# A change to a kernel

A Trainium2 kernel in Tile for eight cores. Each change is traced through the code before it is run; then its result is given, and at the end why.

## The inputs

From the reference program:

~~~python
kernel_name = 'mk_recurrent_d1_jaxref_r2_9564ea'
_drawn_inputs = setup_float32
def setup_float32(seed: int=0):
    np.random.seed(seed)
    _w = jnp.asarray
    def _L0_attn_setup():
        import jax, jax.numpy as jnp
        import numpy as np
        D_MODEL = 1024
        N_HEADS = 16
        HEAD_DIM = D_MODEL // N_HEADS
        SCALE = HEAD_DIM ** (-0.5)
        key = jax.random.key(0)
        ks = jax.random.split(key, 9)
        B, L, D = (4, 2048, D_MODEL)
        s = 1.0 / np.sqrt(D)
        inp = {'x': jax.random.normal(ks[0], (B, L, D), dtype=jnp.float32)}
        inp['Wq'] = jax.random.normal(ks[1], (D, D), dtype=jnp.float32) * s
        inp['bq'] = jnp.zeros((D,), dtype=jnp.float32)
        inp['Wk'] = jax.random.normal(ks[2], (D, D), dtype=jnp.float32) * s
        inp['bk'] = jnp.zeros((D,), dtype=jnp.float32)
        inp['Wv'] = jax.random.normal(ks[3], (D, D), dtype=jnp.float32) * s
        inp['bv'] = jnp.zeros((D,), dtype=jnp.float32)
        inp['Wo'] = jax.random.normal(ks[4], (D, D), dtype=jnp.float32) * s
        inp['bo'] = jnp.zeros((D,), dtype=jnp.float32)
        return inp
    _L0_attn_in = _L0_attn_setup()
    def _L0_ffn_setup():
        import jax, jax.numpy as jnp
        import numpy as np
        E = 8
        K = 2
        CAP = 256
        H = 1024
        F = 4096
        key = jax.random.key(0)
        ks = jax.random.split(key, 6)
        inp = {'hidden_states': jax.random.normal(ks[0], (2, 512, H), jnp.float32), 'router_w': jax.random.normal(ks[1], (E, H), jnp.float32) * (0.01 / np.sqrt(H)), 'w1': jax.random.normal(ks[2], (F, H), jnp.float32) * (1.0 / np.sqrt(H)), 'b1': jax.random.normal(ks[3], (F,), jnp.float32) * 0.01, 'w2': jax.random.normal(ks[4], (H, F), jnp.float32) * (1.0 / np.sqrt(F)), 'b2': jax.random.normal(ks[5], (H,), jnp.float32) * 0.01}
        return inp
    _L0_ffn_in = _L0_ffn_setup()
    _d = {'L0_attn_x': _L0_attn_in['x'], 'L0_attn_Wq': _L0_attn_in['Wq'], 'L0_attn_bq': _L0_attn_in['bq'], 'L0_attn_Wk': _L0_attn_in['Wk'], 'L0_attn_bk': _L0_attn_in['bk'], 'L0_attn_Wv': _L0_attn_in['Wv'], 'L0_attn_bv': _L0_attn_in['bv'], 'L0_attn_Wo': _L0_attn_in['Wo'], 'L0_attn_bo': _L0_attn_in['bo'], 'L0_ffn_router_w': _L0_ffn_in['router_w'], 'L0_ffn_w1': _L0_ffn_in['w1'], 'L0_ffn_b1': _L0_ffn_in['b1'], 'L0_ffn_w2': _L0_ffn_in['w2'], 'L0_ffn_b2': _L0_ffn_in['b2']}
    _x0 = _d['L0_attn_x']
    _d['L0_attn_x'] = jax.random.normal(jax.random.fold_in(jax.random.key(0), 1), (4, 1024, 1024), dtype=_x0.dtype)
    del _x0
    return _d
def setup_float32(seed=0):
    import zlib
    import numpy as np
    out = dict(_drawn_inputs(seed))
    spreads = {'L0_attn_bq': (0.0, 0.432),
     'L0_attn_bk': (0.0, 0.333),
     'L0_attn_bv': (0.0, 0.1),
     'L0_attn_bo': (0.0, 2.0)}
    factors = {'L0_ffn_b1': 8.0, 'L0_ffn_b2': 8.0}
    for name, (base, spread) in spreads.items():
        noise = np.random.default_rng([zlib.crc32(name.encode()), seed]).standard_normal(out[name].shape)
        drawn = base * np.exp(spread * noise) if base else spread * noise
        out[name] = jnp.asarray(drawn.astype(out[name].dtype))
    for name, factor in factors.items():
        out[name] = (out[name] * factor).astype(out[name].dtype)
    return out
def setup_inputs():
    return {k: jnp.asarray(v).astype(jnp.bfloat16) for k, v in setup_float32(0).items()}
~~~

## The kernel

This version passes the check below.

~~~python
import contextlib
import concourse.bass as bass
from concourse import mybir
from concourse.masks import make_identity, make_upper_triangular
ACT = mybir.ActivationFunctionType
ALU = mybir.AluOpType
AX = mybir.AxisListType
BF = mybir.dt.bfloat16
F32 = mybir.dt.float32
U32 = mybir.dt.uint32
I32 = mybir.dt.int32
ALL8 = ("core_a", "core_b", "hbm")
LOW4 = ("core_b", "hbm")
GROUPS = [list(range(8))]
NB = 4
D = 1024
CAP = 256.0
NT = 32
NU = 8
NG = 2
H = 512
W = 256
def input_shard_spec():
    return {
        "L0_attn_Wq": (ALL8, None),
        "L0_attn_Wk": (ALL8, None),
        "L0_attn_Wv": (ALL8, None),
        "L0_attn_Wo": (LOW4, None),
        "L0_attn_bq": (ALL8,),
        "L0_attn_bk": (ALL8,),
        "L0_attn_bv": (ALL8,),
        "L0_attn_bo": (LOW4,),
        "L0_ffn_w1": (ALL8, None),
        "L0_ffn_b1": (ALL8,),
        "L0_ffn_w2": (None, ALL8),
        "L0_ffn_b2": (LOW4,),
    }
def kernel(tc, ins, outs):
    nc = tc.nc
    out = outs[0]
    x = ins["L0_attn_x"]
    xrows = x[:, :, :].rearrange("b l d -> (b l) d")
    xquar = x[:, :, :].rearrange("b l (c d) -> (b l c) d", d=W)
    orows = out[:, :, :].rearrange("b l d -> (b l) d")
    pid_s = nc.sync.partition_id()
    kvd = nc.dram_tensor("kvd", [NB * D, 128], BF)
    TT = nc.vector.tensor_tensor
    TS = nc.vector.tensor_scalar
    STT = nc.vector.scalar_tensor_tensor
    COPY = nc.vector.tensor_copy
    MM = nc.tensor.matmul
    def after(inst, dep):
        tc.add_manual_dep(inst.ins, dep.ins.name, mybir.DependencyInfo(
            mybir.DependencyClass.Sync, mybir.DependencyReason.DATA), reason="pace")
        return inst
    with (
        tc.sbuf_pool(name="const", bufs=1) as cp,
        tc.sbuf_pool(name="big", bufs=1) as bp,
        tc.sbuf_pool(name="work", bufs=2) as wp,
        tc.psum_pool(name="ps", bufs=2) as pp,
        contextlib.ExitStack() as early,
        contextlib.ExitStack() as late,
        tc.manual_schedule(engines={mybir.EngineType.PE, mybir.EngineType.DVE,
                                    mybir.EngineType.Activation, mybir.EngineType.Pool}),
    ):
        ep = early.enter_context(tc.sbuf_pool(name="early", bufs=1))
        pid_v = nc.vector.partition_id()
        rwn = ep.tile([8, D], BF, name="rwn")
        nc.scalar.dma_start(out=rwn[:], in_=ins["L0_ffn_router_w"][:, :])
        wnat = {n: ep.tile([128, D], BF, name="n_" + n) for n in ("Wk", "Wv", "Wq")}
        nc.scalar.dma_start(out=wnat["Wk"][:], in_=ins["L0_attn_Wk"][:, :])
        xs = ep.tile([128, NB, D], BF, name="xs")
        for b in range(NB):
            nc.sync.dma_start(out=xs[:, b, :], in_=x[b, bass.ds(pid_s * 128, 128), :])
        nc.sync.dma_start(out=wnat["Wv"][:], in_=ins["L0_attn_Wv"][:, :])
        bias_b = cp.tile([128, 7], BF, name="bias_b")
        for i, n in enumerate(("bq", "bk", "bv")):
            nc.sync.dma_start(out=bias_b[:, i:i + 1], in_=ins["L0_attn_" + n][:].rearrange("(p o) -> p o", o=1))
        nc.sync.dma_start(
            out=bias_b[:, 3:7], in_=ins["L0_ffn_b1"][:].rearrange("(t p) -> p t", p=128),
            allow_slow_non_contiguous=True)
        w1n = ep.tile([128, 4, D], BF, name="w1n")
        w2n = ep.tile([128, 8, 512], BF, name="w2n")
        won = ep.tile([128, 2, D], BF, name="won")
        bob = cp.tile([128, W], BF, name="bob")
        b2b = cp.tile([128, W], BF, name="b2b")
        ident = cp.tile([128, 128], BF, name="ident")
        make_identity(nc, ident[:])
        ones = cp.tile([128, 128], BF, name="ones")
        nc.vector.memset(ones[:], 1.0)
        triu = ep.tile([128, 128], BF, name="triu")
        make_upper_triangular(nc, triu[:])
        trim = ep.tile([128, 128], BF, name="trim")
        nc.gpsimd.tensor_tensor(out=trim[:], in0=triu[:], in1=ones[:], op=ALU.subtract)
        iota = ep.tile([128, 128], BF, name="iota")
        nc.gpsimd.iota(iota[:], [[1, 128]], base=0, channel_multiplier=0, allow_small_or_imprecise_dtypes=True)
        iota8 = cp.tile([128, 8], F32, name="iota8")
        nc.gpsimd.iota(iota8[:], [[1, 8]], base=0, channel_multiplier=0, allow_small_or_imprecise_dtypes=True)
        iotp = cp.tile([128, 1], F32, name="iotp")
        nc.gpsimd.iota(iotp[:], [[0, 1]], base=0, channel_multiplier=1, allow_small_or_imprecise_dtypes=True)
        iott = ep.tile([128, NT], F32, name="iott")
        nc.gpsimd.iota(iott[:], [[1, NT]], base=0, channel_multiplier=0, allow_small_or_imprecise_dtypes=True)
        iotL = ep.tile([128, 4, 16], BF, name="iotL")
        nc.gpsimd.iota(iotL[:], [[0, 4], [1, 16]], base=1, channel_multiplier=0, allow_small_or_imprecise_dtypes=True)
        iotc = cp.tile([128, 4], F32, name="iotc")
        nc.gpsimd.iota(iotc[:], [[1, 4]], base=0, channel_multiplier=0, allow_small_or_imprecise_dtypes=True)
        mhalf = cp.tile([128, 1], F32, name="mhalf")
        nc.vector.memset(mhalf[:], -0.5)
        onesf = cp.tile([128, H], BF, name="onesf")
        nc.vector.memset(onesf[:], 1.0)
        segm = ep.tile([128, 16, NT], BF, name="segm")
        nc.gpsimd.memset(segm[:], 1.0)
        nc.gpsimd.memset(segm[:, :, 0:1], 0.0)
        def blocks(ap, n=8):
            return [ap[:, k * 128:(k + 1) * 128] for k in range(n)]
        def evac(dst, src, eng):
            if eng == "A":
                return nc.scalar.copy(dst, src)
            if eng == "V":
                return COPY(out=dst, in_=src)
            n = dst.shape[1] // 2
            nc.scalar.copy(dst[:, :n], src[:, :n])
            return COPY(out=dst[:, n:], in_=src[:, n:])
        def transposed(srcs):
            ps = pp.tile([128, 8, 128], BF, name="tps", bufs=2)
            for j, s in enumerate(srcs):
                nc.tensor.transpose(ps[:, j, :], s, ident[:])
            return ps
        def transpose8(dst, srcs, eng):
            return evac(dst, transposed(srcs)[:], eng)
        fillers = []
        def fill(n=1):
            for _ in range(min(n, len(fillers))):
                fillers.pop(0)()
        def ln_part(xt, h, st6=None):
            if st6 is None:
                st6 = wp.tile([128, 2, 6], F32, name="st6")
            nc.vector.bn_stats(out=st6[:, h, :], in_=xt[:, h * 512:(h + 1) * 512])
            return st6
        def ln_stats(xt, stat, rstd, st6=None):
            if st6 is None:
                st6 = ln_part(xt, 0)
            ln_part(xt, 1, st6)
            nc.vector.bn_aggr(out=stat, in_=st6[:])
            TS(out=rstd, in0=stat[:, 1:2], scalar1=1e-5, scalar2=None, op0=ALU.add)
        def ln_rstd(rstd):
            nc.gpsimd.tensor_tensor(out=rstd, in0=rstd, in1=mhalf[:], op=ALU.pow)
        def ln_apply(xt, stat, rstd):
            xn = wp.tile([128, D], BF, name="xn")
            TS(out=xn[:], in0=xt, scalar1=stat[:, 0:1], scalar2=rstd, op0=ALU.subtract, op1=ALU.mult)
            return xn
        def exchange(dst, src, stream, **kw):
            with tc.collective(replica_groups=GROUPS, shared_outs=[dst], shared_ins=[],
                               sems=1, stream=stream) as cc:
                (recv,) = cc.sems
                inc = cc.remote_dma_broadcast_einops(dst, src, remote_sem=recv, **kw)
                return cc.wait_inc(recv, inc, acquire=[dst], acquire_for_writing=[])
        wT = {}
        def make_wT(n, eng):
            wT[n] = cp.tile([128, 8, 128], BF, name="T_" + n)
            return transpose8(wT[n][:], blocks(wnat[n]), eng)
        stat = ep.tile([128, NB, 2], F32, name="stat")
        rstd = ep.tile([128, NB], F32, name="rstd")
        lps = pp.tile([128, NB + 1, 8], F32, name="sm", bufs=1)
        rT = {}
        xnb = {}
        xT = {}
        def raw_T(b, eng):
            rT[b] = ep.tile([128, 8, 128], BF, name="rT", bufs=2)
            transpose8(rT[b][:], blocks(xs[:, b, :]), eng)
        def logits(b):
            for k in range(8):
                MM(lps[:, b, :], lhsT=rT[b][:, k, :], rhs=rwT[:, k, :], start=(k == 0), stop=(k == 7))
        def normalize(b):
            xnb[b] = ln_apply(xs[:, b, :], stat[:, b, :], rstd[:, b:b + 1])
        def xn_T(xn, eng):
            xo = wp.tile([128, 8, 128], BF, name="xo", bufs=4)
            return xo, transpose8(xo[:], blocks(xn), eng)
        def send_x(b, xo):
            xT[b] = bp.tile([128, 8, 8, 128], BF, name=f"xT{b}", tag="xT", bufs=4)
            exchange(xT[b][:], xo[:], "x", repeat="R p k t -> S p R k t")
        def own_stats(b, st6=None):
            ln_stats(xs[:, b, :], stat[:, b, :], rstd[:, b:b + 1], st6)
        own_stats(0)
        ln_rstd(rstd[:, 0:1])
        part = ln_part(xs[:, 1, :], 0)
        rwT = ep.tile([128, 8, 8], BF, name="rwT")
        rps = pp.tile([128, 8, 8], BF, name="tps", bufs=2)
        for k in range(8):
            nc.tensor.transpose(rps[:, k, :], rwn[:, k * 128:(k + 1) * 128], ident[:8, :8])
        nc.scalar.copy(rwT[:], rps[:])
        raw_T(0, "A")
        for k in range(8):
            MM(lps[:, NB, :], lhsT=ones[:], rhs=rwT[:, k, :], start=(k == 0), stop=(k == 7))
        raw_T(1, "A")
        normalize(0)
        own_stats(1, part)
        xo, _ = xn_T(xnb[0], "V")
        send_x(0, xo)
        logits(0)
        ln_rstd(rstd[:, 1:2])
        own_stats(2)
        raw_T(2, "A")
        logits(1)
        ln_rstd(rstd[:, 2:3])
        own_stats(3)
        raw_T(3, "A")
        logits(2)
        ln_rstd(rstd[:, 3:4])
        normalize(1)
        logits(3)
        lraw = ep.tile([128, NB + 1, 8], F32, name="lraw")
        COPY(out=lraw[:], in_=lps[:])
        lg = ep.tile([128, NB, 8], F32, name="lg")
        top = ep.tile([128, NB, 8], F32, name="top")
        idx = ep.tile([128, NB, 8], U32, name="idx")
        pay = ep.tile([128, NB, 4], F32, name="pay")
        ex4 = ep.tile([128, NB, 8], F32, name="ex4")
        se = ep.tile([128, NB], F32, name="se")
        TT(out=lg[:], in0=lraw[:, NB:NB + 1, :].to_broadcast([128, NB, 8]),
           in1=stat[:, :, 0:1].to_broadcast([128, NB, 8]), op=ALU.mult)
        TT(out=lg[:], in0=lraw[:, 0:NB, :], in1=lg[:], op=ALU.subtract)
        TT(out=lg[:], in0=lg[:], in1=rstd[:].unsqueeze(2).to_broadcast([128, NB, 8]), op=ALU.mult)
        for b in range(NB):
            nc.vector.max(out=top[:, b, :], in_=lg[:, b, :])
        TT(out=ex4[:], in0=top[:], in1=top[:, :, 0:1].to_broadcast([128, NB, 8]), op=ALU.subtract)
        nc.scalar.activation(ex4[:], ex4[:], ACT.Exp)
        xo, _ = xn_T(xnb[1], "A")
        make_wT("Wk", "A")
        make_wT("Wv", "A")
        for b in range(NB):
            nc.vector.max_index(out=idx[:, b, :], in_max=top[:, b, :], in_values=lg[:, b, :])
        COPY(out=pay[:, :, 0:2], in_=idx[:, :, 0:2])
        nc.vector.tensor_reduce(out=se[:], in_=ex4[:], axis=AX.X, op=ALU.add)
        nc.vector.reciprocal(out=se[:], in_=se[:])
        TT(out=pay[:, :, 2:4], in0=ex4[:, :, 0:2], in1=se[:].unsqueeze(2).to_broadcast([128, NB, 2]), op=ALU.mult)
        pall = ep.tile([128, 8, NB, 4], F32, name="pall")
        exchange(pall[:], pay[:], "r", repeat="R p b v -> S p R b v")
        def mine(ap):
            return ap.rearrange("p (b r) -> p b r", r=8)[:, :, bass.ds(pid_v, 1)]
        vals = ep.tile([128, NB, 7], BF, name="vals")
        COPY(out=vals[:, :, 0:1], in_=iotp[:].unsqueeze(1).to_broadcast([128, NB, 1]))
        TS(out=vals[:, :, 1:2], in0=mine(iott[:]), scalar1=1.0, scalar2=None, op0=ALU.add)
        COPY(out=vals[:, :, 3:4], in_=stat[:, :, 0:1])
        COPY(out=vals[:, :, 5:6], in_=rstd[:].unsqueeze(2))
        TT(out=vals[:, :, 4:5], in0=stat[:, :, 0:1], in1=vals[:, :, 3:4], op=ALU.subtract)
        TT(out=vals[:, :, 6:7], in0=rstd[:].unsqueeze(2), in1=vals[:, :, 5:6], op=ALU.subtract)
        send_x(1, xo)
        bias = cp.tile([128, 7], F32, name="bias")
        COPY(out=bias[:], in_=bias_b[:])
        carry = cp.tile([128, NB], F32, name="carry")
        phk = {}
        kvs = {}
        def proj(w, xt, half):
            ps = pp.tile([128, 512], F32, name="mm", bufs=3)
            for k in range(8):
                MM(ps[:], lhsT=wT[w][:, k, :], rhs=xt[:, half * 4:half * 4 + 4, k, :],
                   start=(k == 0), stop=(k == 7))
            return ps
        def phi_act(ps, col):
            ex = wp.tile([128, 512], BF, name="phe")
            nc.scalar.activation(ex[:], ps[:], ACT.Exp, bias=bias[:, col:col + 1])
            re = wp.tile([128, 512], BF, name="phr")
            act = nc.scalar.activation(re[:], ps[:], ACT.Relu, bias=bias[:, col:col + 1])
            return ex, re, act
        def phi_sum(ex, re, tag="ph"):
            ph = wp.tile([128, 512], BF, name=tag)
            STT(out=ph[:], in0=ex[:], scalar=1.0, in1=re[:], op0=ALU.min, op1=ALU.add)
            return ph
        psk = {}
        def k_proj(b, half):
            psk[b, half] = phi_act(proj("Wk", xT[b], half), 1)
            return psk[b, half][2]
        def k_phi(b, half):
            phk[b, half] = phi_sum(*psk[b, half][:2])
        def k_half(b, half):
            k_proj(b, half)
            k_phi(b, half)
        def v_half(b, half):
            v_proj(b, half)
            v_sum(b, half)
        psv = {}
        def v_proj(b, half):
            psv[b, half] = proj("Wv", xT[b], half)
        def v_sum(b, half, between=None):
            kv = ep.tile([128, H], F32, name="kv", bufs=2)
            STT(out=kv[:], in0=psv[b, half][:], scalar=bias[:, 2:3], in1=phk[b, half][:], op0=ALU.add, op1=ALU.mult,
                accum_out=carry[:, b:b + 1] if half == 0 else None)
            kvs[b, half] = ep.tile([128, H], BF, name="kvs", bufs=2)
            if between:
                between()
            nc.vector.tensor_tensor_scan(
                out=kvs[b, half][:], data0=onesf[:], data1=kv[:],
                initial=(0.0 if half == 0 else carry[:, b:b + 1]), op0=ALU.mult, op1=ALU.add)
        def kv_store(b, half):
            ps = pp.tile([128, 4, 128], BF, name="kps", bufs=1)
            for j in range(4):
                nc.tensor.transpose(ps[:, j, :], kvs[b, half][:, j * 128:(j + 1) * 128], ident[:])
            kvt = ep.tile([128, 4, 128], BF, name="kvt", bufs=2)
            nc.scalar.copy(kvt[:], ps[:])
            r0 = b * D + half * H
            nc.sync.dma_start(out=kvd[r0:r0 + H, :].rearrange("(j p) c -> p j c", p=128), in_=kvt[:])
        pe = ep.tile([128, 4, NT], F32, name="pe")
        COPY(out=pe[:].rearrange("p v (b r) -> p v b r", r=8), in_=pall[:].rearrange("p r b v -> p v b r"))
        oh = ep.tile([128, 16, NT], BF, name="oh")
        for j in range(2):
            TT(out=oh[:, j * 8:(j + 1) * 8, :], in0=iota8[:].unsqueeze(2).to_broadcast([128, 8, NT]),
               in1=pe[:, j, :].unsqueeze(1).to_broadcast([128, 8, NT]), op=ALU.is_equal)
        run = ep.tile([128, 16, NT], BF, name="run")
        nc.vector.tensor_tensor_scan(
            out=run[:].rearrange("p a t -> p (a t)"), data0=segm[:].rearrange("p a t -> p (a t)"),
            data1=oh[:].rearrange("p a t -> p (a t)"), initial=0.0, op0=ALU.mult, op1=ALU.add)
        ev1 = k_proj(0, 0)
        for ft in range(4):
            after(nc.sync.dma_start(out=w1n[:, ft, :], in_=ins["L0_ffn_w1"][ft * 128:(ft + 1) * 128, :]), ev1)
        after(nc.sync.dma_start(out=wnat["Wq"][:], in_=ins["L0_attn_Wq"][:, :]), ev1)
        pos = pp.tile([128, 16, NT], F32, name="sm", bufs=1)
        MM(pos[:], lhsT=trim[:], rhs=oh[:], start=True, stop=False)
        MM(pos[:], lhsT=ones[:], rhs=run[:], start=False, stop=False)
        MM(pos[:, 8:16, :], lhsT=ones[:], rhs=run[:, 0:8, NT - 1:NT].to_broadcast([128, 8, NT]),
           start=False, stop=True)
        kp = ep.tile([128, 16, NT], BF, name="kp")
        STT(out=kp[:], in0=pos[:], scalar=CAP, in1=oh[:], op0=ALU.is_le, op1=ALU.mult)
        kj = ep.tile([128, 2, NT], F32, name="kj")
        nc.vector.tensor_reduce(
            out=kj[:], in_=kp[:].rearrange("p (j e) t -> p j t e", j=2), axis=AX.X, op=ALU.add)
        kept = ep.tile([128, NT], BF, name="kept")
        TT(out=kept[:], in0=kj[:, 0, :], in1=kj[:, 1, :], op=ALU.max)
        krun = ep.tile([128, NT], BF, name="krun")
        nc.vector.tensor_tensor_scan(
            out=krun[:], data0=onesf[:, :NT], data1=kept[:], initial=0.0, op0=ALU.mult, op1=ALU.add)
        pj = ep.tile([128, 2, NT], F32, name="pj")
        TT(out=pj[:], in0=kj[:], in1=pe[:, 2:4, :], op=ALU.mult)
        TT(out=vals[:, :, 2:3], in0=mine(pj[:, 0, :]), in1=mine(pj[:, 1, :]), op=ALU.add)
        v_proj(0, 0)
        pk = pp.tile([128, 2, NT], F32, name="sm", bufs=1)
        MM(pk[:, 0, :], lhsT=trim[:], rhs=kept[:], start=True, stop=False)
        MM(pk[:, 0, :], lhsT=ones[:], rhs=krun[:], start=False, stop=True)
        MM(pk[:, 1, :], lhsT=ones[:], rhs=kept[:], start=True, stop=True)
        si = ep.tile([128, 3, NT], I32, name="si")
        STT(out=si[:, 0, :], in0=pk[:, 0, :], scalar=127.0, in1=kept[:], op0=ALU.add, op1=ALU.mult)
        TS(out=si[:, 1, :], in0=si[:, 0, :], scalar1=127, scalar2=None, op0=ALU.bitwise_and)
        TS(out=si[:, 2, :], in0=si[:, 0, :], scalar1=7, scalar2=None, op0=ALU.arith_shift_right)
        hif = ep.tile([128, NB, 1], F32, name="hif")
        COPY(out=hif[:], in_=mine(si[:, 1, :]))
        lof = ep.tile([128, NB, 1], F32, name="lof")
        COPY(out=lof[:], in_=mine(si[:, 2, :]))
        ohl = ep.tile([128, NB, 16], BF, name="ohl")
        TT(out=ohl[:], in0=iotL[:], in1=lof[:].to_broadcast([128, NB, 16]), op=ALU.is_equal)
        rhsB = ep.tile([128, NB, 7, 16], BF, name="rhsB")
        TT(out=rhsB[:], in0=ohl[:].unsqueeze(2).to_broadcast([128, NB, 7, 16]),
           in1=vals[:].unsqueeze(3).to_broadcast([128, NB, 7, 16]), op=ALU.mult)
        ohh = ep.tile([128, NB, 128], BF, name="ohh")
        for b in range(NB):
            TS(out=ohh[:, b, :], in0=iota[:], scalar1=hif[:, b, 0:1], scalar2=None, op0=ALU.is_equal)
        fl = ep.tile([128, 2, NT], F32, name="fl")
        STT(out=fl[:, 0, :], in0=pk[:, 1, :], scalar=0.0, in1=iott[:], op0=ALU.is_gt, op1=ALU.mult)
        TS(out=fl[:, 1, :], in0=pk[:, 1, :], scalar1=128.0, scalar2=64.0, op0=ALU.is_ge, op1=ALU.mult)
        k_proj(0, 1)
        pl = pp.tile([128, 112], F32, name="sm", bufs=1)
        for b in range(NB):
            MM(pl[:], lhsT=ohh[:, b, :], rhs=rhsB[:, b, :, :].rearrange("p v s -> p (v s)"), start=(b == 0), stop=(b == NB - 1))
        slo = ep.tile([128, 112], BF, name="slo")
        ev = COPY(out=slo[:], in_=pl[:])
        for i in range(4):
            after(nc.sync.dma_start(out=w2n[:, 2 * i:2 * i + 2, :], in_=ins["L0_ffn_w2"][i * 256:(i + 1) * 256, :].rearrange(
                "(t p) f -> p t f", p=128)), ev)
        sla = ep.tile([128, 8, 112], BF, name="sla")
        exchange(sla[:], slo[:], "r", repeat="R p v -> S p R v")
        w1T = cp.tile([128, 4, 8, 128], BF, name="w1T")
        w2T = cp.tile([128, 4, D], BF, name="w2T")
        woT = cp.tile([128, 8, W], BF, name="woT")
        def fill_w1(ft):
            fillers.append(lambda: transpose8(w1T[:, ft, :, :], blocks(w1n[:, ft, :]), "AV"[ft % 2]))
        def fill_wo(et):
            fillers.append(lambda: transpose8(woT[:, :, et * 128:(et + 1) * 128], blocks(won[:, et, :]), "V"))
        def fill_w2(hh):
            def go():
                ps = transposed([w2n[:, 2 * hh + j, ft * 128:(ft + 1) * 128] for ft in range(4) for j in range(2)])
                COPY(out=w2T[:, :, hh * 256:(hh + 1) * 256], in_=ps[:].rearrange("p (f j) h -> p f (j h)", j=2))
            fillers.append(go)
        for ft in range(4):
            fill_w1(ft)
        fillers.append(lambda: make_wT("Wq", "A"))
        for hh in range(4):
            fill_w2(hh)
        for et in range(2):
            fill_wo(et)
        k_phi(0, 0)
        v_sum(0, 0)
        normalize(2)
        v_proj(0, 1)
        xo2, _ = xn_T(xnb[2], "A")
        k_proj(1, 0)
        kv_store(0, 0)
        sl = ep.tile([128, 7, 16], F32, name="sl")
        def merge(a, b):
            nc.vector.tensor_reduce(out=sl[:, a:b, :].rearrange("p v s -> p (v s)"),
                                    in_=sla[:, :, a * 16:b * 16].rearrange("p r v -> p v r"), axis=AX.X, op=ALU.add)
        merge(0, 3)
        tokf = ep.tile([128, 16], F32, name="tokf")
        STT(out=tokf[:], in0=sl[:, 1, :], scalar=128.0, in1=sl[:, 0, :], op0=ALU.mult, op1=ALU.add)
        tokc = ep.tile([128, 16], F32, name="tokc")
        TS(out=tokc[:], in0=tokf[:], scalar1=-128.0, scalar2=0.0, op0=ALU.add, op1=ALU.max)
        own = ep.tile([128, NG, 1], U32, name="own")
        COPY(out=own[:], in_=tokc[:].rearrange("p (g r) -> p g r", g=NG)[:, :, bass.ds(pid_v, 1)])
        xg = [ep.tile([128, D], BF, name=f"xg{g}") for g in range(NG)]
        gat = []
        for g in range(NG):
            gat.append(nc.gpsimd.indirect_dma_start(
                out=xg[g][:], out_offset=None, in_=xrows,
                in_offset=bass.IndirectOffsetOnAxis(ap=own[:, g, :], axis=0)))
        merge(3, 7)
        gst2 = ep.tile([128, 2, 16], F32, name="gst2")
        slv = sl[:, 3:7, :].rearrange("p (k h) s -> p k h s", h=2)
        TT(out=gst2[:], in0=slv[:, :, 0, :], in1=slv[:, :, 1, :], op=ALU.add)
        gst = ep.tile([128, 2, NG, 1], F32, name="gst")
        for k in range(2):
            COPY(out=gst[:, k, :, :], in_=gst2[:, k, :].rearrange("p (g r) -> p g r", g=NG)[:, :, bass.ds(pid_v, 1)])
        k_phi(0, 1)
        fill()
        v_proj(1, 0)
        gT = {}
        xng = {}
        def g_apply(g):
            xng[g] = ln_apply(xg[g][:], gst[:, 0, g, :], gst[:, 1, g, :])
        def send_g(g, xo):
            gT[g] = bp.tile([128, 8, 8, 128], BF, name=f"gT{g}", tag="xT", bufs=4)
            exchange(gT[g][:], xo[:], "x", repeat="R p k t -> S p R k t")
        g_apply(0)
        xo, ev = xn_T(xng[0], "V")
        send_g(0, xo)
        after(nc.sync.dma_start(out=won[:], in_=ins["L0_attn_Wo"][:, :].rearrange("(t p) d -> p t d", p=128)), ev)
        after(nc.sync.dma_start(out=bob[:], in_=ins["L0_attn_bo"][:].partition_broadcast(128)), ev)
        after(nc.sync.dma_start(out=b2b[:], in_=ins["L0_ffn_b2"][:].partition_broadcast(128)), ev)
        v_sum(0, 1)
        k_phi(1, 0)
        k_proj(1, 1)
        g_apply(1)
        xog1, _ = xn_T(xng[1], "A")
        v_sum(1, 0)
        kv_store(0, 1)
        fill()
        ix4 = ep.tile([128, 16, 4], F32, name="ix4")
        STT(out=ix4[:], in0=tokc[:].unsqueeze(2).to_broadcast([128, 16, 4]), scalar=4.0,
            in1=iotc[:].unsqueeze(1).to_broadcast([128, 16, 4]), op0=ALU.mult, op1=ALU.add)
        own4 = cp.tile([128, NU, 1], U32, name="own4")
        COPY(out=own4[:], in_=ix4[:].rearrange("p (u a) c -> p u (a c)", u=NU)[:, :, bass.ds(pid_v, 1)])
        hp4 = ep.tile([128, 16, 4], F32, name="hp4")
        TS(out=hp4[:], in0=sl[:, 2, :].unsqueeze(2).to_broadcast([128, 16, 4]),
           scalar1=0.5, scalar2=None, op0=ALU.mult)
        hp = cp.tile([128, NU, 1], F32, name="hp")
        COPY(out=hp[:], in_=hp4[:].rearrange("p (u a) c -> p u (a c)", u=NU)[:, :, bass.ds(pid_v, 1)])
        tok = cp.tile([128, 16], U32, name="tok")
        COPY(out=tok[:], in_=tokc[:])
        toks = cp.tile([128, 16], U32, name="toks")
        tk2 = ep.tile([128, 16], F32, name="tk2")
        TS(out=tk2[:], in0=sl[:, 1, :], scalar1=0.5, scalar2=32768.0, op0=ALU.is_lt, op1=ALU.mult)
        STT(out=toks[:], in0=tokf[:], scalar=-128.0, in1=tk2[:], op0=ALU.add, op1=ALU.add)
        TT(out=fl[:, 1, :], in0=fl[:, 1, :], in1=iott[:], op=ALU.add)
        flm = ep.tile([128, 2], F32, name="flm")
        nc.vector.tensor_reduce(out=flm[:, 0:1], in_=fl[:, 0, :], axis=AX.X, op=ALU.max)
        nc.vector.tensor_reduce(out=flm[:, 1:2], in_=fl[:, 1, :], axis=AX.X, op=ALU.min)
        fli = cp.tile([128, 2], I32, name="fli")
        ev = COPY(out=fli[:], in_=flm[:])
        v_proj(1, 1)
        k_phi(1, 1)
        kv_store(1, 0)
        v_sum(1, 1)
        normalize(3)
        fill(3)
        xo3, _ = xn_T(xnb[3], "A")
        send_x(2, xo2)
        send_x(3, xo3)
        send_g(1, xog1)
        kv_store(1, 1)
        fill(4)
        first = nc.sync.value_load(fli[0:1, 1:2], min_val=0, max_val=127)
        copies = iter(range(NT - 1, -1, -1))
        def copy_tiles(n, dep):
            for t in [t for _, t in zip(range(n), copies)]:
                after(nc.sync.dma_start(
                    out=orows[t * 128:(t + 1) * 128, :], in_=xrows[t * 128:(t + 1) * 128, :], cond=(first <= t)), dep)
        kvg, pq, ctr, hT, s2 = {}, {}, {}, {}, {}
        def gather_kv(g):
            kvg[g] = lp.tile([128, 8, 128], BF, name="kvg", bufs=2)
            for r in range(8):
                nc.gpsimd.indirect_dma_start(
                    out=kvg[g][:, r, :], out_offset=None, in_=kvd[:, :],
                    in_offset=bass.IndirectOffsetOnAxis(ap=tok[:, g * 8 + r:g * 8 + r + 1], axis=0))
        def gather_x(u):
            nc.gpsimd.indirect_dma_start(
                out=xf[:, u, :], out_offset=None, in_=xquar,
                in_offset=bass.IndirectOffsetOnAxis(ap=own4[:, u, :], axis=0))
        def q_proj(g):
            pq[g] = [phi_sum(*phi_act(proj("Wq", gT[g], half), 0)[:2], "pq") for half in range(2)]
        def context(g):
            kps = pp.tile([128, 8, 128], BF, name="tps", bufs=2)
            for r in range(8):
                nc.tensor.transpose(kps[:, r, :], kvg[g][:, r, :], ident[:])
            ctx = lp.tile([128, 2, 4, 4, 128], BF, name="ctx")
            for half in range(2):
                for a in range(2):
                    STT(out=ctx[:, a, 0, 2 * half:2 * half + 2, :], in0=kps[:, half * 4 + a:half * 4 + 4:2, :], scalar=0.125,
                        in1=pq[g][half][:].rearrange("p (i a t) -> p a i t", a=2, t=128)[:, a, :, :],
                        op0=ALU.mult, op1=ALU.mult)
            COPY(out=ctx[:, :, 1, :, :], in_=ctx[:, :, 0, :, :])
            COPY(out=ctx[:, :, 2:4, :, :], in_=ctx[:, :, 0:2, :, :])
            ctr[g] = lp.tile([128, 8, 4, 128], BF, name="ctr", bufs=2)
            exchange(ctr[g][:], ctx[:].rearrange("p a c i t -> p (a c) i t"), "c",
                     rearrange="R p S i t -> S p R i t")
        def ffn1(q, then={}, n=0, fts=range(4)):
            if q > 1 and 0 in fts:
                hT[q] = hT[q - 2]
            for ft in fts:
                ps = pp.tile([128, 512], F32, name="mm", bufs=3)
                for k in range(8):
                    MM(ps[:], lhsT=w1T[:, ft, k, :], rhs=gT[q // 2][:, (q % 2) * 4:(q % 2) * 4 + 4, k, :],
                       start=(k == 0), stop=(k == 7))
                act = nc.scalar.activation(hT[q][:, ft, :], ps[:], ACT.Gelu, bias=bias[:, 3 + ft:4 + ft])
                copy_tiles(n, act)
                then.get(ft, lambda: None)()
        def ffn2(u, then={}, n=0):
            yt = lp.tile([128, 2, 2, H], BF, name="yt", bufs=2)
            for a in range(2):
                t0 = (u % 2) * 256 + a * 128
                for h in range(2):
                    ps = pp.tile([128, 512], F32, name="mm", bufs=3)
                    for ft in range(4):
                        MM(ps[:], lhsT=hT[u // 2][:, ft, t0:t0 + 128], rhs=w2T[:, ft, h * H:h * H + H],
                           start=(ft == 0), stop=(ft == 3))
                    ev = nc.scalar.copy(yt[:, a, h, :], ps[:])
                    copy_tiles(n if h else 0, ev)
                    then.get(2 * a + h, lambda: None)()
            yr[u] = lp.tile([128, 8, W], BF, name="yr", bufs=4)
            exchange(yr[u][:], yt[:].rearrange("p a h (c e) -> p (a h c) e", e=W), "y", rearrange="R p S e -> S p R e")
        def out_proj(u):
            sps = pp.tile([128, W], F32, name="sps", bufs=1)
            for r in range(8):
                MM(sps[:], lhsT=ctr[u // 4][:, r, u % 4, :], rhs=woT[:, r, :], start=(r == 0), stop=(r == 7))
            s2[u] = lp.tile([128, W], F32, name="s2", bufs=4)
            TT(out=s2[u][:], in0=sps[:], in1=bob[:], op=ALU.add)
            TS(out=s2[u][:], in0=s2[u][:], scalar1=hp[:, u, 0:1], scalar2=None, op0=ALU.mult)
        def finish_sum(u):
            y = yr[u]
            fin[u] = lp.tile([128, W], F32, name="f", bufs=6)
            TT(out=y[:, 0:4, :], in0=y[:, 0:4, :], in1=y[:, 4:8, :], op=ALU.add)
            TT(out=y[:, 0:2, :], in0=y[:, 0:2, :], in1=y[:, 2:4, :], op=ALU.add)
            TT(out=fin[u][:], in0=y[:, 0, :], in1=y[:, 1, :], op=ALU.add)
            TT(out=fin[u][:], in0=fin[u][:], in1=b2b[:], op=ALU.add)
        def finish(u):
            f = fin[u]
            th = lp.tile([128, W], F32, name="th", bufs=2)
            nc.scalar.activation(th[:], f[:], ACT.Tanh, scale=hp[:, u, 0:1])
            TT(out=f[:], in0=f[:], in1=s2[u][:], op=ALU.mult)
            STT(out=f[:], in0=th[:], scalar=1.0, in1=f[:], op0=ALU.add, op1=ALU.mult)
            res = lp.tile([128, W], BF, name="res", bufs=2)
            TT(out=res[:], in0=f[:], in1=xf[:, u, :], op=ALU.add)
            og[u] = lp.tile([128, 8, W], BF, name="og", bufs=4)
            exchange(og[u][:], res[:], "o", repeat="R p e -> S p R e")
        def scatter(u):
            for a in range(2):
                sc = nc.gpsimd.indirect_dma_start(
                    out=orows, out_offset=bass.IndirectOffsetOnAxis(
                        ap=toks[:, u * 2 + a:u * 2 + a + 1], axis=0),
                    in_=og[u][:, 4 * a:4 * a + 4, :].rearrange("p c e -> p (c e)"), in_offset=None,
                    bounds_check=NB * D - 1, oob_is_err=False)
                tc.declare_no_dep(sc.ins, group="scatter", reason="distinct rows")
                tc.add_to_no_dep_group("scatter", sc.ins)
        hT[0] = cp.tile([128, 4, H], BF, name="hT0")
        hT[1] = cp.tile([128, 4, H], BF, name="hT1")
        q_proj(0)
        ffn1(0)
        fill()
        k_half(2, 0)
        fill()
        v_half(2, 0)
        ffn1(1, fts=(0, 1))
        kv_store(2, 0)
        last = nc.values_load(fli[0:1, 0:1], min_val=0, max_val=NT - 1,
                              skip_runtime_bounds_check_because="a tile index from a max over 0..31")
        def kv_half(b, half):
            k_half(b, half)
            v_half(b, half)
            kv_store(b, half)
        with tc.If(last >= 20):
            kv_half(2, 1)
            with tc.If(last >= 24):
                kv_half(3, 0)
                with tc.If(last >= 28):
                    kv_half(3, 1)
        early.close()
        lp = late.enter_context(tc.sbuf_pool(name="late", bufs=1, reuse_waits="tile"))
        xf = lp.tile([128, NU, W], BF, name="xf")
        yr, fin, og = {}, {}, {}
        def both(*calls):
            def go():
                for fn, u in calls:
                    fn(u)
            return go
        gather_kv(0)
        gather_kv(1)
        for u in range(NU):
            gather_x(u)
        ffn1(1, n=1, fts=(2, 3))
        ffn2(0, n=1)
        ffn2(1, n=1)
        context(0)
        q_proj(1)
        ffn2(2, {1: both((finish_sum, 0)), 3: both((finish_sum, 1))}, n=1)
        ffn2(3, n=1)
        context(1)
        ffn1(2, {0: both((finish_sum, 2)), 1: both((out_proj, 0)), 2: both((finish_sum, 3), (out_proj, 1), (finish, 0)),
                 3: both((finish, 1))}, n=2)
        ffn2(4, {0: both((out_proj, 2)), 2: both((out_proj, 3), (finish, 2))}, n=2)
        ffn2(5, {0: both((out_proj, 4), (finish, 3)), 2: both((out_proj, 5))}, n=6)
        for u in range(4):
            scatter(u)
        ffn1(3, {0: both((out_proj, 6)), 1: both((out_proj, 7), (finish_sum, 4)), 2: both((finish, 4)),
                 3: both((finish_sum, 5), (finish, 5))})
        ffn2(6)
        scatter(4)
        scatter(5)
        ffn2(7)
        finish_sum(6)
        finish(6)
        finish_sum(7)
        finish(7)
        scatter(6)
        scatter(7)
~~~

## The check

Each version is built for the chip and then run in the instruction-level simulator with its race detector on. The run must end, and the outputs must be finite and agree with the reference within bounds. A version can fail by a data race, a semaphore race, a deadlock, NaN or inf, wrong values, a read of memory that it has not written, or a refusal by the build. The simulator fills memory that was never written with NaN and refuses most reads of bytes that still belong to an earlier tile. Tile gives a tile its slot at its first write; tiles of one tag take their slots in the order in which the code first writes them, while other ready work may be reordered; a deadlock over slots is found when the kernel is built.

## Change 1, to the kernel above

~~~diff
--- before.py
+++ after.py
@@ -371,7 +371,7 @@
         w2T = cp.tile([128, 4, D], BF, name="w2T")
         woT = cp.tile([128, 8, W], BF, name="woT")
         def fill_w1(ft):
-            fillers.append(lambda: transpose8(w1T[:, ft, :, :], blocks(w1n[:, ft, :]), "AV"[ft % 2]))
+            fillers.append(lambda: transpose8(w1T[:, ft, :, :], blocks(w1n[:, ft, :]), "A"))
         def fill_wo(et):
             fillers.append(lambda: transpose8(woT[:, :, et * 128:(et + 1) * 128], blocks(won[:, et, :]), "V"))
         def fill_w2(hh):
@@ -388,11 +388,9 @@
             fill_wo(et)
         k_phi(0, 0)
         v_sum(0, 0)
-        normalize(2)
         v_proj(0, 1)
-        xo2, _ = xn_T(xnb[2], "A")
         k_proj(1, 0)
-        kv_store(0, 0)
+        fill()
         sl = ep.tile([128, 7, 16], F32, name="sl")
         def merge(a, b):
             nc.vector.tensor_reduce(out=sl[:, a:b, :].rearrange("p v s -> p (v s)"),
@@ -417,9 +415,9 @@
         gst = ep.tile([128, 2, NG, 1], F32, name="gst")
         for k in range(2):
             COPY(out=gst[:, k, :, :], in_=gst2[:, k, :].rearrange("p (g r) -> p g r", g=NG)[:, :, bass.ds(pid_v, 1)])
+        v_proj(1, 0)
+        kv_store(0, 0)
         k_phi(0, 1)
-        fill()
-        v_proj(1, 0)
         gT = {}
         xng = {}
         def g_apply(g):
@@ -430,17 +428,24 @@
         g_apply(0)
         xo, ev = xn_T(xng[0], "V")
         send_g(0, xo)
-        after(nc.sync.dma_start(out=won[:], in_=ins["L0_attn_Wo"][:, :].rearrange("(t p) d -> p t d", p=128)), ev)
-        after(nc.sync.dma_start(out=bob[:], in_=ins["L0_attn_bo"][:].partition_broadcast(128)), ev)
-        after(nc.sync.dma_start(out=b2b[:], in_=ins["L0_ffn_b2"][:].partition_broadcast(128)), ev)
         v_sum(0, 1)
         k_phi(1, 0)
         k_proj(1, 1)
+        fill()
         g_apply(1)
+        v_proj(1, 1)
         xog1, _ = xn_T(xng[1], "A")
         v_sum(1, 0)
         kv_store(0, 1)
+        normalize(2)
+        fill(2)
+        xo2, _ = xn_T(xnb[2], "A")
+        send_x(2, xo2)
         fill()
+        k_phi(1, 1)
+        v_sum(1, 1)
+        kv_store(1, 0)
+        send_g(1, xog1)
         ix4 = ep.tile([128, 16, 4], F32, name="ix4")
         STT(out=ix4[:], in0=tokc[:].unsqueeze(2).to_broadcast([128, 16, 4]), scalar=4.0,
             in1=iotc[:].unsqueeze(1).to_broadcast([128, 16, 4]), op0=ALU.mult, op1=ALU.add)
@@ -463,18 +468,6 @@
         nc.vector.tensor_reduce(out=flm[:, 1:2], in_=fl[:, 1, :], axis=AX.X, op=ALU.min)
         fli = cp.tile([128, 2], I32, name="fli")
         ev = COPY(out=fli[:], in_=flm[:])
-        v_proj(1, 1)
-        k_phi(1, 1)
-        kv_store(1, 0)
-        v_sum(1, 1)
-        normalize(3)
-        fill(3)
-        xo3, _ = xn_T(xnb[3], "A")
-        send_x(2, xo2)
-        send_x(3, xo3)
-        send_g(1, xog1)
-        kv_store(1, 1)
-        fill(4)
         first = nc.sync.value_load(fli[0:1, 1:2], min_val=0, max_val=127)
         copies = iter(range(NT - 1, -1, -1))
         def copy_tiles(n, dep):
@@ -509,6 +502,7 @@
             ctr[g] = lp.tile([128, 8, 4, 128], BF, name="ctr", bufs=2)
             exchange(ctr[g][:], ctx[:].rearrange("p a c i t -> p (a c) i t"), "c",
                      rearrange="R p S i t -> S p R i t")
+        acts = {}
         def ffn1(q, then={}, n=0, fts=range(4)):
             if q > 1 and 0 in fts:
                 hT[q] = hT[q - 2]
@@ -518,6 +512,7 @@
                     MM(ps[:], lhsT=w1T[:, ft, k, :], rhs=gT[q // 2][:, (q % 2) * 4:(q % 2) * 4 + 4, k, :],
                        start=(k == 0), stop=(k == 7))
                 act = nc.scalar.activation(hT[q][:, ft, :], ps[:], ACT.Gelu, bias=bias[:, 3 + ft:4 + ft])
+                acts[q] = act
                 copy_tiles(n, act)
                 then.get(ft, lambda: None)()
         def ffn2(u, then={}, n=0):
@@ -556,8 +551,10 @@
             STT(out=f[:], in0=th[:], scalar=1.0, in1=f[:], op0=ALU.add, op1=ALU.mult)
             res = lp.tile([128, W], BF, name="res", bufs=2)
             TT(out=res[:], in0=f[:], in1=xf[:, u, :], op=ALU.add)
-            og[u] = lp.tile([128, 8, W], BF, name="og", bufs=4)
-            exchange(og[u][:], res[:], "o", repeat="R p e -> S p R e")
+            if u % 4 == 0:
+                ogs[u // 4] = bp.tile([128, 4, 8, W], BF, name="ogs", tag="xT", bufs=4)
+            og[u] = ogs[u // 4][:, u % 4, :, :]
+            exchange(og[u], res[:], "o", repeat="R p e -> S p R e")
         def scatter(u):
             for a in range(2):
                 sc = nc.gpsimd.indirect_dma_start(
@@ -567,15 +564,20 @@
                     bounds_check=NB * D - 1, oob_is_err=False)
                 tc.declare_no_dep(sc.ins, group="scatter", reason="distinct rows")
                 tc.add_to_no_dep_group("scatter", sc.ins)
+        xf = cp.tile([128, NU, W], BF, name="xf")
         hT[0] = cp.tile([128, 4, H], BF, name="hT0")
         hT[1] = cp.tile([128, 4, H], BF, name="hT1")
         q_proj(0)
-        ffn1(0)
-        fill()
+        kv_store(1, 1)
+        for u in range(NU):
+            gather_x(u)
+        ffn1(0, {ft: fill for ft in range(4)})
+        after(nc.sync.dma_start(out=won[:], in_=ins["L0_attn_Wo"][:, :].rearrange("(t p) d -> p t d", p=128)), acts[0])
+        after(nc.sync.dma_start(out=bob[:], in_=ins["L0_attn_bo"][:].partition_broadcast(128)), acts[0])
+        after(nc.sync.dma_start(out=b2b[:], in_=ins["L0_ffn_b2"][:].partition_broadcast(128)), acts[0])
         k_half(2, 0)
-        fill()
         v_half(2, 0)
-        ffn1(1, fts=(0, 1))
+        ffn1(1, {0: fill, 1: fill}, fts=(0, 1))
         kv_store(2, 0)
         last = nc.values_load(fli[0:1, 0:1], min_val=0, max_val=NT - 1,
                               skip_runtime_bounds_check_because="a tile index from a max over 0..31")
@@ -586,42 +588,43 @@
         with tc.If(last >= 20):
             kv_half(2, 1)
             with tc.If(last >= 24):
+                normalize(3)
+                send_x(3, xn_T(xnb[3], "V")[0])
                 kv_half(3, 0)
                 with tc.If(last >= 28):
                     kv_half(3, 1)
         early.close()
         lp = late.enter_context(tc.sbuf_pool(name="late", bufs=1, reuse_waits="tile"))
-        xf = lp.tile([128, NU, W], BF, name="xf")
-        yr, fin, og = {}, {}, {}
+        yr, fin, og, ogs = {}, {}, {}, {}
         def both(*calls):
             def go():
                 for fn, u in calls:
                     fn(u)
             return go
         gather_kv(0)
-        gather_kv(1)
-        for u in range(NU):
-            gather_x(u)
         ffn1(1, n=1, fts=(2, 3))
         ffn2(0, n=1)
         ffn2(1, n=1)
+        gather_kv(1)
         context(0)
         q_proj(1)
         ffn2(2, {1: both((finish_sum, 0)), 3: both((finish_sum, 1))}, n=1)
         ffn2(3, n=1)
         context(1)
         ffn1(2, {0: both((finish_sum, 2)), 1: both((out_proj, 0)), 2: both((finish_sum, 3), (out_proj, 1), (finish, 0)),
-                 3: both((finish, 1))}, n=2)
-        ffn2(4, {0: both((out_proj, 2)), 2: both((out_proj, 3), (finish, 2))}, n=2)
-        ffn2(5, {0: both((out_proj, 4), (finish, 3)), 2: both((out_proj, 5))}, n=6)
-        for u in range(4):
+                 3: both((finish, 1))}, n=1)
+        ffn2(4, {0: both((out_proj, 2)), 2: both((out_proj, 3), (finish, 2))}, n=1)
+        ffn2(5, {0: both((out_proj, 4), (finish, 3)), 2: both((out_proj, 5))}, n=1)
+        ffn1(3, {0: both((out_proj, 6)), 1: both((out_proj, 7), (finish_sum, 4)), 2: both((finish, 4)),
+                 3: both((finish_sum, 5), (finish, 5))}, n=4)
+        for u in range(2):
             scatter(u)
-        ffn1(3, {0: both((out_proj, 6)), 1: both((out_proj, 7), (finish_sum, 4)), 2: both((finish, 4)),
-                 3: both((finish_sum, 5), (finish, 5))})
         ffn2(6)
-        scatter(4)
-        scatter(5)
+        for u in range(2, 4):
+            scatter(u)
         ffn2(7)
+        for u in range(4, 6):
+            scatter(u)
         finish_sum(6)
         finish(6)
         finish_sum(7)
~~~

### Trace

1. The diff, in order.
 - `fill_w1` evacuates on ACT only.
 - `normalize(2)`, `xn_T(xnb[2])` and `kv_store(0, 0)` move later, with one `fill()` added.
 - `v_proj(1, 0)` moves above `k_phi(0, 1)`.
 - The loads of `won`, `bob` and `b2b` move behind `acts[0]`.
 - `v_proj(1, 1)`, `send_x(2)`, `v_sum(1, 1)`, `kv_store(1, 0)` and `send_g(1)` move up. `xo3`/`send_x(3)` leave and reappear inside `tc.If(last >= 24)`.
 - `og` becomes quarters of `ogs`, tag "xT". `xf` moves from `lp` to `cp`, and `gather_x` moves up.
 - `gather_kv(1)`, copy counts, scatters and `ffn1(3)` are reordered.

2. Fillers. Eleven are queued: w1 0..3, Wq, w2 0..3, wo 0..1. Is each run before its reader? One after `k_proj(1, 0)` (w1 0), one after `k_proj(1, 1)` (w1 1), `fill(2)` (w1 2, 3), then `fill()` (Wq): five before `q_proj(0)` and `ffn1(0)`. `{ft: fill for ft in range(4)}` runs the w2 four, ahead of `ffn2(0)`. `{0: fill, 1: fill}` on `ffn1(1)` runs both wo. The load of `won` is issued in code between these, so the wo transposes have a written source. `bob` and `b2b` are first read in `out_proj(0)` and `finish_sum(0)`, much later. `acts[0]` is set inside `ffn1(0)` before the three `after(...)` calls read it.

3. PSUM tag "mm", three slots. First writes: k00, v00, k01, v01, k10, v10, k11, v11, q half 0, q half 1, ffn1 ft 0. Is each releaser issued before the writer? `v_sum(0, 0)` is issued before k10, the ACT reads of k01 before v10, `v_sum(0, 1)`, printed just above it, before k11, the ACT reads of k10 before v11, `v_sum(1, 0)` before q half 0, and `v_sum(1, 1)`, now before `q_proj(0)`, before ffn1. No circular wait arises. Banks: tps 2, sm 1, mm 3, kps 1, sps 1, which is 8 and unchanged.

4. Two-slot work tags. `phe`/`phr`: k10 reuses k00, freed by `k_phi(0, 0)`; k11 reuses k01, freed by `k_phi(0, 1)`; the q halves reuse k10 and k11, freed by `k_phi(1, 0)` and `k_phi(1, 1)`, both before. `kvs`: (1,0) needs `kv_store(0, 0)`, which now follows `v_proj(1, 0)` and still precedes `v_sum(1, 0)`. (1,1) needs `kv_store(0, 1)`, printed before. (2,0) needs `kv_store(1, 0)`, and (2,1) needs `kv_store(1, 1)`, after `q_proj(0)` and before the If. `carry` column 1 is written by `v_sum(1, 0)` before `v_sum(1, 1)` reads it.

5. `xn`, two slots: order is now 0, 1, g0, g1, 2, 3. Each reuse follows the `xn_T` of the tile two back. `xo`, four slots: xo0, xo1, xog0, xog1, xo2, xo3. xo2 takes xo0, released by `send_x(0)`; xo3 takes xo1, released by `send_x(1)`.

6. Tag "xT", four slots of 8·8·128·2 = 16384 bytes. `ogs` is 4·8·256·2 = 16384, the same. First writes: xT0, xT1, gT0, xT2, gT1, xT3 (conditional), ogs0, ogs1. gT1 needs xT0, last read by `v_proj(0, 1)`. xT3 needs xT1, last read by `v_proj(1, 1)`. ogs0 starts at `finish(0)` inside `ffn1(2)`; gT0's last reader is `ffn1(1, n=1, fts=(2, 3))`, and xT2's are in `kv_half(2, 1)`. ogs1 starts at `finish(4)` in `ffn1(3)`, and gT1, still being read there, need not be its slot, since xT2 and xT3 are dead. Could a peer write ogs0 while this core still reads gT0? The exchange names the slice in `shared_outs=[dst]`, the same arrangement by which gT1 takes over xT0. The four slices are disjoint, so no scatter reads bytes that a later exchange writes.

7. The collective inside `tc.If(last >= 24)`. Do all cores take the same branch? `fli` comes from `pk`, from `kept`, from `pall` and replicated constants, and `pall` is the broadcast with every core's rows. The inputs are equal everywhere, so all enter or none. If not taken, xT3 is neither written nor read, as both `kv_half(3, ...)` calls are in the same branch. `xs`, `stat` and `rstd` are in `ep`, which closes after the If. How the builder counts a collective's receive semaphore under an untaken branch is not in the printed lines. No later exchange uses stream "x", so no printed later wait on that stream depends on it.

8. `xf` in `cp`. The closure name is bound before `gather_x(0)`. `own4` is written before. SBUF adds 4096 bytes beside `early`. Rough sum: cp about 42 KiB, bp 64, wp about 20.5, ep about 67, near 194 KiB against the roughly 208 KiB usable. The `late` pool loses 16 KiB of `og` plus 4 KiB of `xf`. Space closes well away from the limit.

9. Output copies. `zip(range(n), copies)` stops on the range first, so none is dropped. Counts: 2 (ffn1(1) tail), 2 each for ffn2(0) to ffn2(3) makes 10, ffn1(2) 4 makes 14, ffn2(4) and ffn2(5) 2 each makes 18, ffn1(3) 16 makes 34, capped at 32. All copies are issued in code before `scatter(0)`, so the scattered rows are ordered behind the copies of `orows`. Scatters: 0-1, 2-3, 4-5, 6-7, eight in all, each after its `finish`.

10. Late tags. `ffn1(2)` overwrites hT[0] after `ffn2(0)` and `ffn2(1)`; `ffn1(3)` overwrites hT[1] after `ffn2(2)` and `ffn2(3)`. `s2`, four slots: `out_proj(6)` needs `finish(2)` in `ffn2(4)`, and `out_proj(7)` needs `finish(3)` in `ffn2(5)`; both precede. `yr` 4 to 7 need `finish_sum` 0 to 3, all earlier. `kvg` 1 is gathered before `context(1)`; its table rows are stored in or before the If.

11. `og[u]` is now an access pattern, not a tile: `exchange(og[u], ...)` passes shape [128, 8, 256] as before, and `og[u][:, 4 * a:4 * a + 4, :]` slices the same bytes. `ogs` is bound before the first `finish`. The DMA operands are SBUF and DRAM, legal.

12. Weighing: slots, filler counts, copy coverage and release order all close. The riskiest new access is the `send_x(3)` exchange in a branch, closed as far as printed lines go by the uniform value of `last` and by both readers sitting in the same branch. The reuse of "xT" by `ogs` is closed by the `shared_outs=[dst]` acquisition after gT0's last matmul. A pass is forecast, with residual doubt about the builder's handling of a conditional collective.

Verdict before the run: it passes the check (chance of passing: 70 in 100).

### Result

The version passed the check.

## Why change 1 passed

A near version deadlocked:

~~~text
concourse.bass_interp.DeadlockException: Deadlock detected!
Tile og_1714 (needed by I-1715, InstRemoteDMABroadcastHostgenTriggerAnt from kernel.py::153) is waiting for a slot of tag 'og' (without tag= or offset=, a tile's tag is its name) of pool 'late' (bufs=4); all of that tag's slots are held by og_1475, og_1498, og_1553, og_1595.
If the tiles on a line above must be live at the same time, raise bufs= for their tag or give some of them another tag.
Core 0, ins I-1716, InstRegisterAlu from kernel.py::153 deadlocked waiting for instruction I-1715, InstRemoteDMABroadcastHostgenTriggerAnt from kernel.py::153 to start in instruction I-1716
[cut]
~~~

From that version to this one:

~~~diff
--- before.py
+++ after.py
@@ -552,6 +552,8 @@
             res = lp.tile([128, W], BF, name="res", bufs=2)
             TT(out=res[:], in0=f[:], in1=xf[:, u, :], op=ALU.add)
-            og[u] = lp.tile([128, 8, W], BF, name="og", bufs=4)
-            exchange(og[u][:], res[:], "o", repeat="R p e -> S p R e")
+            if u % 4 == 0:
+                ogs[u // 4] = bp.tile([128, 4, 8, W], BF, name="ogs", tag="xT", bufs=4)
+            og[u] = ogs[u // 4][:, u % 4, :, :]
+            exchange(og[u], res[:], "o", repeat="R p e -> S p R e")
         def scatter(u):
             for a in range(2):
@@ -594,5 +596,5 @@
         early.close()
         lp = late.enter_context(tc.sbuf_pool(name="late", bufs=1, reuse_waits="tile"))
-        yr, fin, og = {}, {}, {}
+        yr, fin, og, ogs = {}, {}, {}, {}
         def both(*calls):
             def go():
~~~

The easiest place to break is the `og` storage, because change 1 moves `scatter(0)` to `scatter(3)` behind `ffn1(3, ...)` as well, so that every `scatter` follows it, whose callbacks call `finish(4)` and `finish(5)`. Before the change, `scatter(0)` to `scatter(3)` stood ahead of `ffn1(3)`, so the four `og` slots could be released before the fifth tile.

The near version kept `og[u] = lp.tile(..., name="og", bufs=4)` with the moved scatters. Its message has `og_1714` waiting while four `og` tiles hold every slot; the fifth in code order is that of `finish(4)`. The only readers that release them are scatters, written after that exchange. PE, DVE, Activation and Pool follow code order, so the exchange waits for a scatter that comes after it.

The line that prevents this is `ogs[u // 4] = bp.tile([128, 4, 8, W], ..., tag="xT", bufs=4)`. Four outputs share one 16384-byte slot, so eight outputs need two of the four `xT` slots. `xT2`, `xT3` and `gT0` have their last readers before `ffn1(2)`, where `finish(0)` first writes `ogs` 0, so `ogs` 0 and 1 both get slots without any scatter, even while `gT1` is still read.

The rule, from the message and the stated slot behaviour: when all slots of its tag are held, a tile's first write waits until one is released, so the releasing reader must not come after that write in fixed order.

The trace in hindsight. The forecast was right. Step 6 decided it: equal 16384-byte tiles, and for `ogs1` a slot other than that of `gT1`, "since xT2 and xT3 are dead". It never set the moved scatters against the old four-slot `og` tag, the hazard the near run exposes. Step 7 left conditional counting to unseen lines. By the tools' rules the announced wait executes nothing by default, a dependent inside an arm waits for that arm's count, and the join pads arms to the largest. The pass settles in the simulator, for these inputs, its doubt about the conditional `send_x(3)`; a chip run was not run.

To carry over. When readers such as scatters are moved behind later producers in a manually ordered kernel, count the tiles of their tag first written before the first releasing reader. Where the waiting write and the releasing reader are on the same engine, in its fixed order, that count must not exceed `bufs`, or the storage must be regrouped onto slots that are already dead.
